# A change to a kernel

A Trainium2 kernel in raw Bass. Each change is traced through the code before it is run; then its result is given, and at the end why.

## The inputs

The reference program's inputs, by name, type and shape:

~~~text
x: float32 [6250, 512]
src: int32 [106250]
dst: int32 [106250]
L0_gnn_Wq: float32 [512, 512]
L0_gnn_bq: float32 [512]
L0_gnn_Wv: float32 [512, 512]
L0_gnn_bv: float32 [512]
L0_gnn_Wg: float32 [512, 512]
L0_gnn_bg: float32 [512]
L0_gnn_gamma: float32 [512]
L0_gnn_beta: float32 [512]
~~~

## The kernel

This version passes the check below. Parts that the changes do not touch are left out, as marked.

~~~python
from contextlib import ExitStack
import numpy as np
import concourse.bass as bass
from concourse import mybir
F32 = mybir.dt.float32
F32R = mybir.dt.float32r
F16 = mybir.dt.float16
BF16 = mybir.dt.bfloat16
I32 = mybir.dt.int32
U32 = mybir.dt.uint32
U16 = mybir.dt.uint16
ALU = mybir.AluOpType
ACT = mybir.ActivationFunctionType
AX = mybir.AxisListType
P = 128
LEAD = 18
BIG = 4096.0
PAIR = 520
# ... lines 19 to 24 left out
def done(n):
    return n + (1 + LEAD)
def freed(n, depth):
    return n + (1 + LEAD - depth)
def build_layer(nc, x, src, dst, Wq, bq, Wv, bv, Wg, bg, gamma, beta, out):
    N, D = x.shape
    E = src.shape[0]
    B = D // P
    TILES = -(-N // P)
    FULL = N // P
    TAIL = N - FULL * P
    CHUNKS = -(-E // P)
    GROUPS = -(-CHUNKS // P)
    GROUP, STAIRS = 9, 4
    HOTS = GROUP - STAIRS
    HIST_TILES = -(-CHUNKS // (3 * GROUP))
    SCALED = HIST_TILES + 4
# ... lines 42 to 44 left out
    PAIRS = 4
# ... lines 46 to 50 left out
    NORM_EPS = 1e-10
    FUSED = 12
    QV_TILES = TILES - FUSED
# ... lines 54 to 67 stand in the diff
    values = nc.dram_tensor("values", [TILES * P, D], F32).ap()
    combined = nc.dram_tensor("gcn_plus_values", [TILES * P, D], F32).ap()
    turned_x = nc.dram_tensor("turned_x", [TILES * P, 2 * D], F32).ap()
    ctx = ExitStack()
    with ctx:
# ... lines 73 to 79 left out
        weights = sb("weights", [P, 4, B, D], F32R)
        gathered = sb("gathered", [P, RING * PAIR], F32R)
        pairs = sb("pairs", [P, PAIRS, PAIR], F32)
        operands = sb("operands", [P, 8, D], F32R)
        stage = sb("stage", [P, 6, D], F32)
        combine = sb("combine", [P, D], F32)
        bias = sb("bias", [P, 2, D], F32)
# ... lines 87 to 94 left out
        ident = sb("ident", [P, P], F32)
# ... lines 96 to 104 left out
        zeros_r = sb("zeros_r", [P, P], F32R)
# ... lines 106 to 110 left out
        moment_sums = sb("moment_sums", [P, 8], F32)
        sums = sb("sums", [P, B, 4], F32R)
# ... lines 113 to 115 left out
        small = sb("small", [P, 16], F32)
        first_node = sb("first_node", [P, TILES], F32)
        ones = sb("ones", [1, P], F32)
# ... lines 119 to 125 stand in the diff
        dst_nat = part(0).bitcast(I32)
        src_nat = part(12).bitcast(I32)
        src_f = part(13)
        dst_i = part(3).bitcast(I32)
        mod_i = part(4).bitcast(I32)
        div_i = part(5).bitcast(I32)
# ... lines 132 to 177 left out
        def plain(ap):
            return ap.bitcast(F32)
# ... lines 180 to 193 left out
        for name in (
            "setup_done", "pads_set", "dst_loaded", "src_loaded", "bias_loaded", "g_x_turned",
            "pair_hi", "pair_split", "factors_ready", "squared", "dst_placed", "own_added", "own_linked", "own_loaded", "combined_stored",
            "combine_loaded", "m_split", "v_kept", "q_biased", "rows_bias_loaded",
            "moment_split", "o_turned", "consts_set", "columns_ready", "undo_ready", "stairs_ready", "bias_summed", "degrees_flat", "degrees_turned", "chunk_indexed", "extra_indexed", "extra_staged",
# ... lines 199 to 205 stand in the diff
            "ranges_turned", "schedule_ready", "dst_staged", "bins_used", "bins_ready", "g_x_split",
            "degrees_summed", "dinv_ready", "chunk_hot",
            "extra_ready", "gcn_summed", "v_summed", "spread_step", "extremes_turned",
# ... lines 209 to 215 left out
        x_loaded = [sem(f"x_loaded{n}") for n in range(3)]
        xt_stored = [sem(f"xt_stored{n}") for n in range(4)]
        v_stored = [sem(f"v_stored{n}") for n in range(3)]
# ... lines 219 to 234 left out
            return seq * PER_TILE + k
        def nth(t):
            return (t + FUSED) % TILES
# ... lines 238 to 257 stand in the diff
            return t % QV_RING if t < QV_TILES else 1 + nth(t) % 2
        def v_stores_before(t):
            return t // QV_RING + (v_slot(t) > 0) * (FUSED // 2) if t < QV_TILES else nth(t) // 2
# ... lines 261 to 265 left out
        def _(sp):
# ... lines 267 to 278 left out
            sp.wait_ge(s["pads_set"], 1)
            last_group(dst, dst_nat, s["dst_loaded"])
            def g_load(t):
                r, n = rows_of(t), x_slot(t)
                if t in (WIDE + 2, WIDE + 3):
                    sp.wait_ge(s["degrees_summed"], 1)
                else:
                    sp.wait_ge(s["g_x_turned"], freed(t, 2 if t < WIDE + 2 else 4))
                sp.dma_start(stage[0:r, n, :], dram_rows(x, t, r)).then_inc(g_x_loaded[n], 16)
            def raw_load(raw, weight, arrived):
                sp.dma_start(raw, weight.rearrange("(k p) n -> p k n", p=P)).then_inc(s[arrived], 16)
# ... lines 290 to 296 left out
            sp.dma_start(bias[:, 0, :], row(bq)).then_inc(s["bias_loaded"], 16)
            sp.dma_start(bias[:, 1, :], row(bv)).then_inc(s["bias_loaded"], 16)
            sp.dma_start(bias_raw, row(bg)).then_inc(s["bias_loaded"], 16)
            def xt_view(t):
                return dram_rows(turned_x, t, P).rearrange("p (l d) -> p l d", d=D)
            def xt_store(t):
                sp.wait_ge(s["g_x_split"], done(t))
                both = plain(operands[:, :, :]).rearrange("p (l n) d -> p l n d", l=2)[:, :, t % 4, :]
                sp.dma_start(xt_view(t), both).then_inc(xt_stored[t % 4], 16)
            def table_store(t):
                sp.wait_ge(s["pair_split"], t + 1)
                sp.dma_start(dram_rows(table, t, P), pairs[:, t % PAIRS, :]).then_inc(pair_stored[t % PAIRS], 16)
            def x_load(t, j):
                sp.wait_ge(s["q_summed"], done(nth(FULL - QV_RING + j)) if t < QV_RING else freed(nth(t), QV_RING))
                both = plain(operands[:, :, :]).rearrange("p (l n) d -> p l n d", l=2)[:, :, 1 + j, :]
                sp.dma_start(both, xt_view(t)).then_inc(x_loaded[j], 16)
# ... lines 313 to 323 left out
            for n in range(4):
                sp.wait_ge(xt_stored[n], 16 * len(range(n, QV_TILES, 4)))
# ... lines 326 to 329 left out
            for n in range(PAIRS):
                sp.wait_ge(pair_stored[n], 16 * len(range(n, TILES, PAIRS)))
            def own_load(seq):
                sp.wait_ge(s["own_added"], freed(seq, 1))
                sp.dma_start(own_rows, dram_rows(table, seq, P)).then_inc(s["own_loaded"], 16)
            def combine_load(seq):
# ... lines 336 to 341 stand in the diff
                sp.wait_ge(o_stored[n % 4], n // 4 * 16)
                sp.wait_ge(s["combined_stored"], n * 16 + 16)
                sp.dma_start(stage[:, 2 + n % 4, :], dram_rows(combined, n, P)).then_inc(oc_loaded[n % 4], 16)
            def out_x_load(n, r):
                sp.wait_ge(s["o_stats2"], freed(n, 2))
                sp.dma_start(stage[0:r, n % 2, :], dram_rows(x, n, r)).then_inc(ox_loaded[n % 2], 16)
            for q in range(-HEAD, STEPS):
                seq, k = q // PER_TILE, q % PER_TILE
                if q >= 0 and k == 2:
                    own_load(seq)
                if q >= 0 and k == 10:
# ... lines 353 to 369 stand in the diff
                for t, at in in_flight(sin_at, TILES, q):
                    if at == 0 and t + 3 < TILES:
                        v_load(3 + t + TILES)
                if q == OUT_AT:
                    sp.wait_ge(s["moment_split"], 8)
                    sp.dma_start(bias[:, 1, :], row(beta)).then_inc(s["rows_bias_loaded"], 16)
# ... lines 376 to 380 left out
            for n in range(4):
                sp.wait_ge(o_stored[n], 16 * len(range(n, TILES, 4)))
        @block.gpsimd
        def _(pool):
# ... lines 385 to 388 left out
            pool.memset(ident[:, :], 0.0).then_inc(s["consts_set"], 1)
# ... lines 390 to 465 left out
        def _(act):
# ... lines 467 to 497 left out
            def stairs(b):
                act.wait_ge(s["bins_used"], freed(b, 2))
                for n in range(STAIRS):
                    last = act.activation(mod_hot[b % 2][:, HOTS + n, :], iota_bf[:, :], ACT.Sign,
                                          bias=column(stair_edge, b * STAIRS + n))
# ... lines 503 to 514 left out
            def q_normalise(t):
                q, st = q_tile(t), stats[:, nth(t) % 3, :]
                act.wait_ge(s["q_scaled"], done(nth(t)))
                act.activation(q, q, ACT.Relu, scale=st[:, 3:4], bias=st[:, 4:5],
                               accum_out=column(row_sum, t)).then_inc(s["q_kept"], 1)
# ... lines 520 to 529 left out
            for t in range(0, TILES):
# ... lines 531 to 548 left out
                if t == 36:
                    act.wait_ge(s["raw_split"], 1 + 2 * B)
# ... lines 551 to 564 left out
            def store_combined(seq):
                act.wait_ge(s["gcn_combined"], done(seq))
                act.dma_start(dram_rows(combined, seq, P), combine[:, 0:D]).then_inc(s["combined_stored"], 16)
            def m_round(g):
# ... lines 569 to 582 stand in the diff
                act.copy(operands[:, 2 * slot, :], turned_banks[slot][:, :]).then_inc(s["o_hi"], 1)
            def o_root(n, j, which):
                st = stats[:, j, :]
                act.wait_ge(s[f"o_stats{which}"], done(n))
                act.activation(operands[:, 5 + n % 2, :], stage[:, 2 + j, :], ACT.Square, bias=st[:, 1:2],
                               accum_out=st[:, 2:3]).then_inc(s[f"o_squared{which}"], 1)
                act.wait_ge(s[f"o_squared{which}"], n + 1)
                act.activation(st[:, 2:3], st[:, 2:3], ACT.Sqrt, bias=ln_eps, scale=1.0 / D)\
                    .then_inc(s[f"o_root{which}"], 1)
            def o_last(n, j, r):
                z = stage[0:r, 2 + j, :]
                act.wait_ge(s["o_final"], done(n))
                act.activation(z, z, ACT.Identity, scale=stats[0:r, j, 3:4], bias=stats[0:r, j, 4:5])\
                    .then_inc(s["o_scaled2"], 1)
                act.wait_ge(s["o_scaled2"], done(n))
                act.dma_start(dram_rows(out, n, r), z).then_inc(o_stored[j], 16)
            for q in range(-HEAD, STEPS + DRAIN):
                seq, k = q // PER_TILE, q % PER_TILE
# ... lines 601 to 607 stand in the diff
                    if at == late(t, 12):
                        q_root(t)
                    if at == late(t, 15):
                        q_normalise(t)
                if q == ANGLES + 2:
                    act.wait_ge(s["angle_ready"], 1)
                    act.activation(cos_sin[:, :], cos_sin[:, :], ACT.Sin).then_inc(s["cos_sin_ready"], 1)
                    act.wait_ge(s["cos_sin_ready"], 1)
                    act.copy(cs[:, :, 0:2], cos_sin[:, :].rearrange("p (t c) -> p t c", c=2)).then_inc(s["cs_rounded"], 1)
                    m_round(0)
                    m_round(1)
                for t, at in in_flight(cos_at, TILES, q):
# ... lines 620 to 632 stand in the diff
                    if at == out_late(n, 10):
                        o_root(n, n % 4, 1)
                    if at == out_late(n, 13):
# ... lines 636 to 639 left out
        def _(dve):
            def linked(name, item, count):
                step = [0]
                def link(ins, apart=False):
                    step[0] += 1
                    ins.then_inc(s[name], 1)
                    if apart:
                        wait_apart(dve, s[name], item * count + step[0])
                    else:
                        dve.wait_ge(s[name], item * count + step[0])
# ... lines 650 to 657 left out
            dve.memset(plain(zeros_r[:, :]), 0.0).then_inc(s["ident_ready"], 1)
            dve.memset(ln_eps, LN_EPS)
            dve.memset(ones[:, :], 1.0).then_inc(s["ident_ready"], 1)
            dve.memset(row_sum[:, :], 0.0)
            dve.wait_ge(s["consts_set"], 3)
            dve.tensor_copy(ident_r[:, :], ident[:, :]).then_inc(s["ident_ready"], 1)
# ... lines 664 to 666 left out
            dve.tensor_tensor(g_lo, raws[0], plain(g_hi), ALU.subtract).then_inc(s["raw_split"], 1)
            def keep_columns(n, ap):
                dve.wait_ge(s["edges_turned"], 2 * n + 1)
                dve.tensor_copy(ap[:, 0:B * P], edge_banks[2 * n][:, :]).then_inc(s["edges_kept"], 1)
                dve.wait_ge(s["edges_turned"], 2 * n + 2)
                dve.tensor_copy(ap[:, B * P:COLS], edge_banks[2 * n + 1][:, 0:COLS - B * P]).then_inc(s["edges_kept"], 1)
# ... lines 673 to 679 left out
            dve.tensor_scalar(stair_edge.rearrange("p (b c) -> p b c", c=STAIRS),
                              dst_mod[:, 0:3 * HIST_TILES * GROUP].rearrange("p (b c) -> p b c", c=GROUP)[:, :, HOTS:GROUP],
                              -1.0, 0.5, ALU.mult, ALU.add).then_inc(s["columns_ready"], 1)
# ... lines 683 to 774 left out
            def bins(b):
# ... lines 776 to 780 left out
                for c in range(HOTS):
                    last = dve.tensor_scalar(mod_hot[half][:, c, :], iota_bf[:, :], column(dst_mod, c0 + c), None,
# ... lines 783 to 790 left out
            def v_keep(t):
                slot = v_slot(t)
# ... lines 793 to 845 left out
            def place_in_tile(seq):
                at = seq % 2 * PER_TILE
                dve.wait_ge(s["dst_staged"], seq + 1)
                dve.tensor_scalar(dst_in_tile[:, at:at + PER_TILE], dst_slots[:, at:at + PER_TILE], float(seq * P), None,
                                  ALU.subtract).then_inc(s["dst_placed"], 1)
            def chunk(seq, k):
# ... lines 852 to 860 left out
                dve.wait_ge(s["chunk_summed"], freed(n, HOT))
# ... lines 862 to 864 left out
            def add_own(seq):
# ... lines 866 to 871 left out
                dve.scalar_tensor_tensor(combine[:, :], lo, column(own_scale, seq), combine[:, :],
                                         ALU.mult, ALU.add).then_inc(s["own_added"], 1)
            def extra_chunks(seq, surplus):
                with dve.If(surplus > 0):
                    with dve.Fori(0, surplus):
# ... lines 877 to 879 left out
                        dve.tensor_scalar(extra_hot[:, :], iota_bf[:, :], extra_dst[:, 0:1],
                                          scale_of(extra_row), ALU.is_equal, ALU.mult).then_inc(s["extra_ready"], 1)
                        dve.reg_add(extras_done, extras_done, 1)
            def combine_tile(seq):
                dve.wait_ge(s["own_added"], done(seq))
                dve.wait_ge(s["gcn_summed"], done(seq))
                dve.scalar_tensor_tensor(combine[:, :], gcn_banks[seq % 2][:, :], column(dinv, seq), combine[:, :],
                                         ALU.mult, ALU.add).then_inc(s["gcn_combined"], 1)
# ... lines 888 to 890 left out
            def spread_extremes():
                dve.wait_ge(s["q_kept"], done(TILES - 1))
                link(dve.tensor_tensor(h, row_sum[:, :], row_sum[:, :], ALU.mult))
                for n, op in enumerate((ALU.max, ALU.min)):
                    link(dve.tensor_reduce(small[:, n:n + 1], h[:, 0:FULL], AX.X, op))
                    link(dve.tensor_tensor(small[0:TAIL, n:n + 1], small[0:TAIL, n:n + 1], h[0:TAIL, FULL:TILES], op))
# ... lines 897 to 911 stand in the diff
                for turn in (TURN_HI, TURN_MID, TURN_LO):
                    link(dve.scalar_tensor_tensor(h, turns, -turn, h, ALU.mult, ALU.add))
                link(dve.tensor_scalar(h, h, 3.1415925, -3.1415925, ALU.min, ALU.max))
                link(dve.tensor_copy(pair[:, :, 1], h))
                link(dve.scalar_tensor_tensor(turns, h, -1.0, h, ALU.mult, ALU.max))
                dve.tensor_scalar(pair[:, :, 0], turns, -1.0, HALF_PI, ALU.mult, ALU.add).then_inc(s["angle_ready"], 1)
            def split_angles():
                dve.wait_ge(s["cs_rounded"], 1)
                dve.tensor_tensor(both_parts[:, :], ident[0:4, 0:2], ident[0:4, 2:4], ALU.add)
                dve.tensor_tensor(cs[:, :, 2:4], pair, plain(cs[:, :, 0:2]), ALU.subtract).then_inc(s["cs_split"], 1)
            def m_split(g):
                f_hi, f_lo, v_hi, v_lo = m_parts(g)
                t, sweep = g % TILES, g // TILES
                dve.wait_ge(s["m_hi"], done(g))
# ... lines 926 to 953 stand in the diff
                                  plain(operands[:, 2 * slot, :]), ALU.subtract).then_inc(s["o_split"], 1)
            def o_norm(n, slot):
                st = stats[:, 4 + slot, :]
# ... lines 957 to 964 left out
                dve.tensor_scalar(st[:, 4:6], pair, st[:, 7:8], None, ALU.mult).then_inc(s["o_norm_ready"], 1)
# ... lines 966 to 968 left out
            def o_mix(n, j):
                z, slot = stage[:, 2 + j, :], n % 2
# ... lines 971 to 1001 left out
            for q in range(-HEAD, STEPS + DRAIN):
# ... lines 1003 to 1011 left out
                    if k == 16:
                        add_own(seq)
# ... lines 1014 to 1020 stand in the diff
                    if at == late(t, 10):
                        q_variance(t)
                    if at == late(t, 13):
                        q_factors(t)
                if q == ANGLES:
# ... lines 1026 to 1030 left out
                if q == ANGLES + 5:
                    split_angles()
                if q == ANGLES + 6:
                    m_split(0)
                    m_split(1)
                for t, at in in_flight(cos_at, TILES, q):
# ... lines 1037 to 1049 stand in the diff
                    if at == 5 and n < FULL:
                        o_split(n + 1, (n + 1) % 2)
                    if at == 5:
# ... lines 1053 to 1060 left out
        def _(pe):
# ... lines 1062 to 1067 left out
            def products(out_ap, pairs, start, stop):
                for n, ((a_hi, a_lo), (b_hi, b_lo)) in enumerate(pairs):
                    pe.matmul(out_ap, a_hi, b_hi, start=start and n == 0, stop=False, skip_group_check=True)
                    pe.matmul(out_ap, a_hi, b_lo, start=False, stop=False, skip_group_check=True)
                    last = pe.matmul(out_ap, a_lo, b_hi, start=False, stop=stop and n == len(pairs) - 1,
# ... lines 1073 to 1076 left out
            def turn_edges(n, source):
                for g in range(GROUPS):
                    last = pe.transpose(edge_banks[2 * n + g // B][:, g % B * P:(g % B + 1) * P],
                                        source[:, g * P:(g + 1) * P], ident[:, :])
                    if g in (B - 1, GROUPS - 1):
                        last.then_inc(s["edges_turned"], 1)
# ... lines 1083 to 1107 left out
            def turn(bank_, x_in, r):
                for b in range(B):
                    last = pe.transpose(bank_[:, b * P:b * P + r], x_in[0:r, b * P:(b + 1) * P], ident[0:r, 0:r])
# ... lines 1111 to 1116 left out
            def bins(b):
# ... lines 1118 to 1120 left out
                for c in range(GROUP):
                    at = UNIT_AT if c < HOTS else STAIR_AT
                    last = pe.matmul(banks[5][:, at:at + TILES], mod_hot[half][:, c, :], div_hot[half][:, c, 0:TILES],
                                     start=False, stop=False, skip_group_check=True)
                last.then_inc(s["bins_used"], 1)
            def g_product(t, n, r, blocks):
                pairs = [((operands[:, t % 4, b * P:b * P + r], operands[:, 4 + t % 4, b * P:b * P + r]),
                          (g_hi[:, b, :], g_lo[:, b, :])) for b in blocks]
                return products(banks[3 + n][0:r, :], pairs, blocks[0] == 0, blocks[-1] == B - 1)
            def x_product(bank_, slot, blocks, which):
                pairs = [((operands[:, slot, b * P:(b + 1) * P], operands[:, 4 + slot, b * P:(b + 1) * P]),
                          (weights[:, which, b, :], weights[:, which + 1, b, :])) for b in blocks]
                return products(bank_[:, :], pairs, blocks[0] == 0, blocks[-1] == B - 1)
            def qv_beside_g(t):
# ... lines 1135 to 1138 left out
                x_product(banks[5], t % 4, range(B), 2).then_inc(s["v_summed"], 1)
                if t > QV_TILES:
                    pe.wait_ge(s["q_biased"], done(nth(t) - 1))
                x_product(banks[0], t % 4, range(B), 0).then_inc(s["q_summed"], 1)
            def g_tile(t, n, r):
# ... lines 1144 to 1146 left out
                pe.wait_ge(s["g_kept"], freed(t, 2))
# ... lines 1148 to 1168 left out
            def chunk(seq, k):
                hi, lo = halves(row_ring[k % RING])
                if k == 0:
                    pe.wait_ge(s["gcn_combined"], freed(seq, 2))
# ... lines 1173 to 1177 left out
            def end_tile(seq, surplus):
                with pe.If(surplus > 0):
                    with pe.Fori(0, surplus):
# ... lines 1181 to 1184 left out
                                  skip_group_check=True)
                        pe.matmul(gcn_banks[seq % 2][:, :], extra_hot[:, :], lo, start=False, stop=False,
                                  skip_group_check=True).then_inc(s["extra_summed"], 1)
# ... lines 1188 to 1195 stand in the diff
                        pe.wait_ge(s["g_kept"], done(FULL))
                    if t == 2:
                        pe.wait_ge(s["setup_done"], 1)
                    if t >= QV_RING:
                        pe.wait_ge(s["v_kept"], freed(nth(t), QV_RING))
                        pe.wait_ge(s["q_biased"], freed(nth(t), QV_RING))
                    x_product(banks[2 + j], 1 + j, [0, 1], 2)
                if at == 1:
                    x_product(banks[2 + j], 1 + j, [2, 3], 2).then_inc(s["v_summed"], 1)
                if at == 2:
                    if t == 0:
                        pe.wait_ge(s["v_kept"], done(FUSED - 1))
                    x_product(banks[5 + j], 1 + j, [0, 1], 0)
                if at == 3:
                    x_product(banks[5 + j], 1 + j, [2], 0)
                if at == 4:
# ... lines 1212 to 1223 stand in the diff
                r = rows_of(t)
                f_hi, f_lo, v_hi, v_lo = m_parts(g)
                f, v = (f_hi[0:r], f_lo[0:r]), (v_hi[0:r], v_lo[0:r])
                for b in blocks:
                    f_b = f[0][:, b * P:(b + 1) * P], f[1][:, b * P:(b + 1) * P]
                    if sweep == 0 and b == 0:
# ... lines 1230 to 1234 left out
                    last = products(banks[3 + b][:, :], [(f_b, v)], False, False)
                return last
            def m_begin(sweep):
                if sweep == 0:
# ... lines 1239 to 1252 stand in the diff
                if at == 0:
                    pe.wait_ge(s["m_split"], done(g))
                if at < 3:
                    last = m_products(g, ([0, 1], [2], [3])[at])
                    if at == 2:
                        last.then_inc(s["m_summed"], 1)
            def turn_sums():
                pe.wait_ge(s["sums_kept"], 1)
                for b in range(B):
                    last = pe.matmul(banks[2][:, 2 * b:2 * b + 2], sum_rows[:, b * P:(b + 1) * P], both_parts[:, :],
                                     start=True, stop=True)
                last.then_inc(s["sums_turned"], 1)
            def o_turn(n, slot):
                pe.wait_ge(s["o_split"], freed(n, 2))
                pe.wait_ge(s["o_norm_ready"], freed(n, 2))
                turn(turned_banks[slot], q_tile(n), P).then_inc(s["o_turned"], 1)
            def o_pairs(slot, blocks):
                hi, lo = operands[:, 2 * slot, :], operands[:, 2 * slot + 1, :]
                return [(hi[:, b * P:(b + 1) * P], lo[:, b * P:(b + 1) * P]) for b in blocks]
            def o_norms(n, slot, b):
                both = turned_banks[slot]
                (hi, lo), = o_pairs(slot, [b])
                pe.matmul(both[:, 0:4], hi, sums[:, b, :], start=b == 0, stop=False, skip_group_check=True)
# ... lines 1276 to 1282 stand in the diff
                slot = n % 2
                if at == 0:
                    if n < FULL:
                        o_turn(n + 1, (n + 1) % 2)
                    pe.wait_ge(s["o_split"], done(n))
                    pe.wait_ge(s["o_stats1"], freed(n, 2))
                    for b in (0, 1):
                        o_product(0, slot, [b])
                        o_norms(n, slot, b)
                if at in (1, 2):
                    o_product(0, slot, [at + 1])
                    last = o_norms(n, slot, at + 1)
# ... lines 1295 to 1300 stand in the diff
                if at == 5:
                    o_product(1, slot, [3]).then_inc(s["o_products"], 1)
            for q in range(-HEAD, STEPS + DRAIN):
                seq, k = q // PER_TILE, q % PER_TILE
                for t, at in in_flight(qv_at, QV_TILES, q):
                    qv_step(t, at)
                if q == ANGLES:
                    turn_extremes()
                if q == ANGLES + 1:
                    spread_factor()
                if q == COS_AT:
# ... lines 1312 to 1318 stand in the diff
                for t, at in in_flight(sin_at, TILES, q):
                    m_step(1, t, at)
# ... lines 1321 to 1327 stand in the diff
                    pe.wait_ge(s["q_biased"], done(FUSED - 1))
                if 0 <= q < STEPS:
                    if k == AHEAD:
# ... lines 1331 to 1349 left out
~~~

## The check

Each version is built for the chip and then run in the instruction-level simulator with its race detector on. The run must end, and the outputs must be finite and agree with the reference within bounds. A version can fail by a data race, a semaphore race, a deadlock, NaN or inf, wrong values, a read of memory that it has not written, or a refusal by the build. The simulator fills memory that was never written with NaN and refuses most reads of bytes that still belong to an earlier tile. The race detector takes semaphore waits and drains, with what follows from them, as order. Queue order serves between TensorE's matmuls and transposes, except in the row-tile case below; on another engine it does not order a compute instruction's write after an earlier compute instruction's read, whatever the distance. It also counts as data races, when nothing orders them, two engines on one PSUM bank and 32-partition quadrant, reads included; two matmuls from different row tiles of one tiling mode into one bank and quadrant; and two Pool instructions in which different Q7 cores both read or both write the same 16 partitions, the cores being counted from each operand's start partition. A wait on an engine's compute instruction covers its earlier compute instructions. Most reads of SBUF or PSUM bytes last written under another tensor's name are refused, padding included.

## Change 1, to the kernel above

~~~diff
--- before.py
+++ after.py
@@ -54,14 +54,16 @@
     QV_RING = 3
     STEPS = TILES * PER_TILE
     HEAD, DRAIN = 6 * QV_RING, 24
-    LAST_QV = 6 * (QV_TILES - 1 - QV_RING)
-    ANGLES = LAST_QV + 9
+    SPLIT_QV = QV_TILES - QV_RING
+    SPLIT_AT = 6 * (SPLIT_QV - QV_RING)
+    ANGLES = SPLIT_AT + 3 * (QV_RING - 1) + 8
     COS_AT = ANGLES + 7
     COS_END = COS_AT + 10 * (TILES - 1) // 3 + 3
-    SIN_AT = COS_END + 6
+    SIN_AT = COS_END + 2
     SIN_END = SIN_AT + 3 * (TILES - 1) + 3
-    OUT_AT = SIN_END + 6
-    assert B == 4 and TAIL and FULL == 48 and SCALED < QV_TILES and OUT_AT + 7 * FULL < STEPS
+    OUT_AT = SIN_END + 3
+    OUT_STEPS = STEPS - 10 - OUT_AT
+    assert B == 4 and TAIL and FULL == 48 and SCALED < QV_TILES and OUT_STEPS >= 7 * FULL
     assert 3 * GROUP * HIST_TILES <= COLS and 3 * STAIRS * HIST_TILES <= D and CHUNKS + PER_TILE <= COLS
     assert PER_TILE % RING == 0 and PER_TILE % HOT == 0
     table = nc.dram_tensor("scaled_g", [TILES * P, PAIR], F32).ap()
@@ -119,7 +121,7 @@
         banks = [bank(f"bank{n}") for n in range(8)]
         gcn_banks = banks[0:2]
         edge_banks = banks[6], banks[7], banks[0], banks[6]
-        sum_rows = stage[0:4, 2, :]
+        sum_rows = pairs[0:4, 3, 0:D]
         turned_banks = banks[2], banks[7]
         ln_eps = small[:, 15:16]
         part = lambda n, w=COLS: nodes[:, n * COLS:n * COLS + w]
@@ -199,7 +201,7 @@
             "chunk_summed", "extra_landed", "extra_summed", "raw_rounded",
             "g_summed", "g_x_hi", "g_kept", "degrees_kept", "root_taken",
             "gcn_combined", "q_summed", "q_rect", "q_stats", "q_root", "q_scaled",
-            "q_kept", "angle_ready", "cos_sin_ready", "m_summed", "m_hi", "moment_ready",
+            "q_kept", "angle_ready", "cos_sin_ready", "m_summed", "m_hi", "cos_taken", "cos_taken_act", "moment_fixed",
             "moment_hi", "sums_kept", "sums_turned", "cs_rounded", "o_products", "o_hi", "o_norm_ready", "o_stats1", "o_squared1", "o_squared2",
             "o_final", "o_scaled2", "dve_chain", "edges_f", "ident_ready", "raw_split",
             "edges_turned", "edges_kept", "limits_ready", "limits_turned", "ranges_ready",
@@ -238,20 +240,25 @@
         def q_tile(t):
             return tile_of(nodes, nth(t))
         def qv_at(t):
-            return 6 * (t - QV_RING)
+            return 6 * (t - QV_RING) if t < SPLIT_QV else SPLIT_AT + 3 * (t - SPLIT_QV)
         def cos_at(t):
             return COS_AT + 10 * t // 3
         def sin_at(t):
             return SIN_AT + 3 * t
         def out_at(n):
-            return OUT_AT + 7 * n
+            return OUT_AT + OUT_STEPS * n // FULL
         def out_late(n, at):
             return at if n < FULL else at + max(0, STEPS - 7 - out_at(FULL))
+        SPLIT_TILE = {4: 13, 6: 15, 7: 2, 9: 3, 10: 4, 12: 5, 13: 6, 15: 7}
         def late(t, at):
-            return at - 2 - at // 3 if t == QV_TILES - 1 and at > 4 else at
+            if t >= SPLIT_QV:
+                return SPLIT_TILE[at]
+            return min(at, SPLIT_AT + SPLIT_TILE[at] - qv_at(t))
         def m_parts(g):
             slot = g % 4
-            return [operands[:, 4 * slot + n, :] if slot < 2 else weights[:, slot, n, :] for n in range(4)]
+            return [weights[:, slot, n, :] if slot < 2 else operands[:, 4 * slot - 8 + n, :] for n in range(4)]
+        def moment_weights(which, part, b):
+            return weights[:, 2 - 2 * which + part, b, :]
         def m_values(g):
             return stage[:, g % 4, :] if g % 4 < 2 else pairs[:, g % 4 - 1, 0:D]
         def v_slot(t):
@@ -336,6 +343,8 @@
                 sp.wait_ge(s["combined_stored"], seq * 16)
                 sp.dma_start(combine[:, :], dram_rows(values, seq, P)).then_inc(s["combine_loaded"], 16)
             def v_load(g):
+                if g < TILES:
+                    sp.wait_ge(v_stored[v_slot(g)], 16 * (v_stores_before(g) + 1))
                 sp.wait_ge(s["m_split"], freed(g, 4))
                 sp.dma_start(m_values(g), dram_rows(values, g % TILES, P)).then_inc(mv_loaded[g % 4], 16)
             def combined_load(n):
@@ -353,17 +362,16 @@
                     sp.wait_ge(v_stored[v_slot(seq)], 16 * (v_stores_before(seq) + 1))
                     combine_load(seq)
                 for t, at in in_flight(qv_at, QV_TILES, q):
-                    if at == 4 and t + QV_RING < QV_TILES:
+                    if at == 4 and t < SPLIT_QV:
                         x_load(t + QV_RING, t % QV_RING)
                 if q == ANGLES:
-                    for t in (FULL - 1, FULL, QV_TILES - 3, QV_TILES - 2, QV_TILES - 1):
-                        sp.wait_ge(v_stored[v_slot(t)], 16 * (v_stores_before(t) + 1))
+                    for g in range(3):
+                        v_load(g)
+                if q == ANGLES + 8:
                     sp.wait_ge(s["v_kept"], done(TILES - 1))
                     sp.wait_ge(s["q_biased"], done(TILES - 1))
                     sp.dma_start(bias[:, 1, :], row(bg)).then_inc(s["rows_bias_loaded"], 16)
                     sp.dma_start(bias[:, 0, :], row(gamma)).then_inc(s["rows_bias_loaded"], 16)
-                    for g in range(3):
-                        v_load(g)
                 for t, at in in_flight(cos_at, TILES, q):
                     if at == 0:
                         v_load(3 + t)
@@ -569,14 +577,18 @@
                 f_hi, _, v_hi, _ = m_parts(g)
                 t, sweep = g % TILES, g // TILES
                 act.wait_ge(s["m_summed"], freed(g, 4))
+                if g == 2:
+                    act.wait_ge(s["v_summed"], done(TILES - 1))
                 act.copy(f_hi, q_tile(t))
                 act.wait_ge(mv_loaded[g % 4], g // 4 * 16 + 16)
                 act.activation(v_hi, m_values(g), ACT.Copy, scale=column(cos_sin, t * 2 + sweep))\
                     .then_inc(s["m_hi"], 1)
-            def moments_hi(sweep):
-                for b in range(B):
-                    act.wait_ge(s["moment_ready"], 4 * sweep + b + 1)
-                    act.copy(weights[:, 2 * sweep, b, :], stage[:, 2 + b, :]).then_inc(s["moment_hi"], 1)
+            def take_cosines(b):
+                act.wait_ge(s["m_summed"], done(FULL))
+                act.copy(stage[:, 2 + b, :], banks[3 + b][:, :]).then_inc(s["cos_taken_act"], 1)
+            def moment_hi(sweep, b):
+                act.wait_ge(s["moment_fixed"], 4 * sweep + b + 1)
+                act.copy(moment_weights(sweep, 0, b), stage[:, 2 + b, :]).then_inc(s["moment_hi"], 1)
             def o_round(n, slot):
                 act.wait_ge(s["o_turned"], done(n))
                 act.wait_ge(s["o_products"], freed(n, 2))
@@ -601,7 +613,7 @@
                 if 0 < q < STEPS and seq > 0 and k == 6:
                     store_combined(seq - 1)
                 for t, at in in_flight(qv_at, QV_TILES, q):
-                    if at == 6:
+                    if at == (6 if t < SPLIT_QV else SPLIT_TILE[6]):
                         v_store(t)
                     if at == late(t, 9):
                         q_rectify(t)
@@ -620,13 +632,18 @@
                     if at == 1:
                         m_round(2 + t)
                 if q == COS_END:
-                    moments_hi(0)
+                    take_cosines(1)
+                    take_cosines(3)
+                for b in range(B):
+                    if q == COS_END + 10 + b:
+                        moment_hi(0, b)
                 for t, at in in_flight(sin_at, TILES, q):
                     if at == 1 and t + 2 < TILES:
                         m_round(2 + t + TILES)
                 if q == SIN_END:
-                    moments_hi(1)
                     o_round(0, 0)
+                    for b in range(B):
+                        moment_hi(1, b)
                 for n, at in in_flight(out_at, TILES, q):
                     if at == 3 and n < FULL:
                         o_round(n + 1, (n + 1) % 2)
@@ -897,15 +914,15 @@
                 dve.tensor_scalar(small[:, 1:2], small[:, 1:2], -1.0, None, ALU.mult).then_inc(s["spread_step"], 1)
             def scale_angles():
                 dve.wait_ge(s["extremes_turned"], 1)
-                link(dve.tensor_reduce(small[0:1, 2:3], banks[3][0:1, 0:P], AX.X, ALU.max))
-                link(dve.tensor_reduce(small[0:1, 3:4], banks[3][0:1, P:2 * P], AX.X, ALU.max))
+                link(dve.tensor_reduce(small[0:1, 2:3], banks[6][0:1, 0:P], AX.X, ALU.max))
+                link(dve.tensor_reduce(small[0:1, 3:4], banks[6][0:1, P:2 * P], AX.X, ALU.max))
                 link(dve.tensor_tensor(small[0:1, 4:5], small[0:1, 2:3], small[0:1, 3:4], ALU.add))
                 link(dve.tensor_scalar(small[0:1, 4:5], small[0:1, 4:5], 4.0, None, ALU.mult))
                 link(dve.reciprocal(small[0:1, 5:6], small[0:1, 4:5]))
                 dve.tensor_scalar(small[0:1, 6:7], small[0:1, 5:6], PI, None, ALU.mult).then_inc(s["spread_step"], 1)
             def reduce_angles():
                 dve.wait_ge(s["factor_spread"], 1)
-                link(dve.tensor_copy(small[:, 7:8], banks[2][:, 0:1]))
+                link(dve.tensor_copy(small[:, 7:8], banks[5][:, 0:1]))
                 link(dve.tensor_scalar(h, h, small[:, 7:8], None, ALU.mult))
                 link(dve.tensor_scalar(turns, h, 1.0 / (2 * PI), ROUND, ALU.mult, ALU.add))
                 link(dve.tensor_scalar(turns, turns, ROUND, None, ALU.subtract))
@@ -926,28 +943,33 @@
                 dve.tensor_tensor(f_lo, q_tile(t), plain(f_hi), ALU.subtract)
                 dve.scalar_tensor_tensor(v_lo, m_values(g), column(cos_sin, t * 2 + sweep),
                                          plain(v_hi), ALU.mult, ALU.subtract).then_inc(s["m_split"], 1)
-            def moments(sweep):
-                dve.wait_ge(s["m_summed"], done(sweep * TILES + FULL))
+            def take_cosines(b):
+                dve.wait_ge(s["m_summed"], done(FULL))
+                dve.tensor_copy(stage[:, 2 + b, :], banks[3 + b][:, :]).then_inc(s["cos_taken"], 1)
+            def keep_sums():
+                dve.tensor_copy(sum_rows, banks[7][0:4, :]).then_inc(s["sums_kept"], 1)
+            def split_sums():
                 dve.wait_ge(s["rows_bias_loaded"], 32)
-                if sweep == 0:
-                    dve.tensor_copy(sum_rows, banks[7][0:4, :]).then_inc(s["sums_kept"], 1)
-                    dve.wait_ge(s["sums_turned"], 1)
-                    link(dve.tensor_copy(moment_sums[:, :], banks[2][:, 0:8]))
-                    split_sums = moment_sums[:, :].rearrange("p (b c) -> p b c", c=2)
-                    link(dve.tensor_copy(sums[:, :, 0:2], split_sums))
-                    link(dve.tensor_tensor(sums[:, :, 2:4], split_sums, plain(sums[:, :, 0:2]), ALU.subtract))
-                    link(dve.tensor_scalar(moment_sums[:, :], moment_sums[:, :], -1.0, None, ALU.mult))
-                else:
-                    dve.wait_ge(s["moment_split"], 4)
-                for b in range(B):
-                    at = 2 * b + sweep
-                    dve.scalar_tensor_tensor(stage[:, 2 + b, :], bias[:, 1, :], moment_sums[:, at:at + 1],
-                                             banks[3 + b][:, :], ALU.mult, ALU.add).then_inc(s["moment_ready"], 1)
-                for b in range(B):
-                    dve.wait_ge(s["moment_hi"], 4 * sweep + b + 1)
-                    dve.tensor_tensor(weights[:, 2 * sweep + 1, b, :], stage[:, 2 + b, :],
-                                      plain(weights[:, 2 * sweep, b, :]), ALU.subtract)\
-                        .then_inc(s["moment_split"], 1)
+                dve.wait_ge(s["sums_turned"], 1)
+                link(dve.tensor_copy(moment_sums[:, :], banks[2][:, 0:8]))
+                by_block = moment_sums[:, :].rearrange("p (b c) -> p b c", c=2)
+                link(dve.tensor_copy(sums[:, :, 0:2], by_block))
+                link(dve.tensor_tensor(sums[:, :, 2:4], by_block, plain(sums[:, :, 0:2]), ALU.subtract))
+                link(dve.tensor_scalar(moment_sums[:, :], moment_sums[:, :], -1.0, None, ALU.mult))
+            def fix_cosines(b):
+                dve.wait_ge(s["cos_taken"], 2)
+                dve.wait_ge(s["cos_taken_act"], 2)
+                dve.scalar_tensor_tensor(stage[:, 2 + b, :], bias[:, 1, :], moment_sums[:, 2 * b:2 * b + 1],
+                                         stage[:, 2 + b, :], ALU.mult, ALU.add).then_inc(s["moment_fixed"], 1)
+            def take_sines(b):
+                dve.wait_ge(s["m_summed"], done(TILES + FULL))
+                dve.wait_ge(s["moment_split"], 4)
+                dve.scalar_tensor_tensor(stage[:, 2 + b, :], bias[:, 1, :], moment_sums[:, 2 * b + 1:2 * b + 2],
+                                         banks[3 + b][:, :], ALU.mult, ALU.add).then_inc(s["moment_fixed"], 1)
+            def moment_lo(sweep, b):
+                dve.wait_ge(s["moment_hi"], 4 * sweep + b + 1)
+                dve.tensor_tensor(moment_weights(sweep, 1, b), stage[:, 2 + b, :],
+                                  plain(moment_weights(sweep, 0, b)), ALU.subtract).then_inc(s["moment_split"], 1)
             def o_split(n, slot):
                 dve.wait_ge(s["o_hi"], done(n))
                 dve.tensor_tensor(operands[:, 2 * slot + 1, :], turned_banks[slot][:, :],
@@ -1014,7 +1036,7 @@
                 if q == STEPS:
                     combine_tile(FULL)
                 for t, at in in_flight(qv_at, QV_TILES, q):
-                    if at == 4:
+                    if at == (4 if t < SPLIT_QV else SPLIT_TILE[4]):
                         v_keep(t)
                     if at == late(t, 7):
                         q_bias(t)
@@ -1037,13 +1059,31 @@
                     if at == 1:
                         m_split(2 + t)
                 if q == COS_END:
-                    moments(0)
+                    take_cosines(0)
+                    take_cosines(2)
+                if q == COS_END + 3:
+                    keep_sums()
+                if q == COS_END + 7:
+                    split_sums()
+                for b in range(B):
+                    if q == COS_END + 9 + b:
+                        fix_cosines(b)
+                    if q == COS_END + 13 + b:
+                        moment_lo(0, b)
                 for t, at in in_flight(sin_at, TILES, q):
                     if at == 1 and t + 2 < TILES:
                         m_split(2 + t + TILES)
                 if q == SIN_END:
-                    moments(1)
+                    take_sines(0)
+                    take_sines(1)
+                if q == SIN_END + 1:
+                    take_sines(2)
+                    take_sines(3)
+                if q == SIN_END + 2:
                     o_split(0, 0)
+                for b in range(B):
+                    if q == SIN_END + 3 + b // 2:
+                        moment_lo(1, b)
                 if q == OUT_AT + 2:
                     dve.wait_ge(s["rows_bias_loaded"], 48)
                 for n, at in in_flight(out_at, TILES, q):
@@ -1188,8 +1228,25 @@
                         pe.reg_add(extras_done, extras_done, 1)
                 pe.matmul(gcn_banks[seq % 2][:, 0:8], zero_bf[:, :], zero_bf[:, 0:8], start=False, stop=True,
                           skip_group_check=True).then_inc(s["gcn_summed"], 1)
+            def split_qv_step(t, at):
+                j = t % QV_RING
+                if at == 0:
+                    pe.wait_ge(x_loaded[j], t // QV_RING * 16 + 16)
+                    pe.wait_ge(s["q_biased"], freed(nth(t), QV_RING))
+                if at in (0, 1, 2):
+                    last = x_product(banks[5 + j], 1 + j, ([0, 1], [2], [3])[at], 0)
+                if at == 2:
+                    last.then_inc(s["q_summed"], 1)
+                if at == 9:
+                    pe.wait_ge(s["v_kept"], freed(nth(t), QV_RING))
+                if at in (9, 10, 11):
+                    last = x_product(banks[2 + j], 1 + j, ([0, 1], [2], [3])[at - 9], 2)
+                if at == 11:
+                    last.then_inc(s["v_summed"], 1)
             def qv_step(t, at):
                 j = t % QV_RING
+                if t >= SPLIT_QV:
+                    return split_qv_step(t, at)
                 if at == 0:
                     pe.wait_ge(x_loaded[j], t // QV_RING * 16 + 16)
                     if t == 1:
@@ -1212,12 +1269,12 @@
                     x_product(banks[5 + j], 1 + j, [3], 0).then_inc(s["q_summed"], 1)
             def turn_extremes():
                 pe.wait_ge(s["spread_step"], 1)
-                pe.matmul(banks[3][0:1, 0:P], small[:, 0:1], ident[:, :], start=True, stop=True)
-                pe.matmul(banks[3][0:1, P:2 * P], small[:, 1:2], ident[:, :], start=True, stop=True)\
+                pe.matmul(banks[6][0:1, 0:P], small[:, 0:1], ident[:, :], start=True, stop=True)
+                pe.matmul(banks[6][0:1, P:2 * P], small[:, 1:2], ident[:, :], start=True, stop=True)\
                     .then_inc(s["extremes_turned"], 1)
             def spread_factor():
                 pe.wait_ge(s["spread_step"], 2)
-                pe.matmul(banks[2][:, 0:1], ones[:, :], small[0:1, 6:7], start=True, stop=True)\
+                pe.matmul(banks[5][:, 0:1], ones[:, :], small[0:1, 6:7], start=True, stop=True)\
                     .then_inc(s["factor_spread"], 1)
             def m_products(g, blocks):
                 t, sweep = g % TILES, g // TILES
@@ -1239,14 +1296,14 @@
                     pe.wait_ge(s["v_kept"], done(TILES - 1))
                     pe.wait_ge(s["q_biased"], done(TILES - 1))
                     pe.wait_ge(s["cs_split"], 1)
-                else:
-                    pe.wait_ge(s["moment_ready"], 4)
                 pe.wait_ge(s["m_split"], done(sweep * TILES))
                 if sweep == 0:
-                    pe.matmul(banks[7][:, :], zeros_r[:, :], operands[:, 2, :], start=True, stop=False,
+                    pe.matmul(banks[7][:, :], zeros_r[:, :], m_parts(0)[2], start=True, stop=False,
                               skip_group_check=True)
                 for b in range(B):
-                    pe.matmul(banks[3 + b][:, :], zeros_r[:, :], operands[:, 4 * sweep + 2, :],
+                    if sweep == 1:
+                        pe.wait_ge(s["cos_taken_act" if b % 2 else "cos_taken"], b // 2 + 1)
+                    pe.matmul(banks[3 + b][:, :], zeros_r[:, :], m_parts(sweep * TILES)[2],
                               start=True, stop=False, skip_group_check=True)
             def m_step(sweep, t, at):
                 g = t + sweep * TILES
@@ -1276,7 +1333,7 @@
                 return pe.matmul(both[:, 0:2], lo, sums[:, b, 0:2], start=False, stop=b == B - 1,
                                  skip_group_check=True)
             def o_product(which, slot, blocks):
-                pairs = [(f, (weights[:, 2 * which, b, :], weights[:, 2 * which + 1, b, :]))
+                pairs = [(f, (moment_weights(which, 0, b), moment_weights(which, 1, b)))
                          for b, f in zip(blocks, o_pairs(slot, blocks))]
                 return products(banks[3 + 2 * slot + which][:, :], pairs, blocks[0] == 0, blocks[-1] == B - 1)
             def out_step(n, at):
@@ -1295,6 +1352,8 @@
                     if at == 2:
                         last.then_inc(s["o_normed"], 1)
                 if at == 3:
+                    if n == 0:
+                        pe.wait_ge(s["moment_split"], 8)
                     o_product(1, slot, [0, 1])
                 if at == 4:
                     o_product(1, slot, [2])
@@ -1312,7 +1371,7 @@
                     m_begin(0)
                 for t, at in in_flight(cos_at, TILES, q):
                     m_step(0, t, at)
-                if q == COS_END:
+                if q == COS_END + 5:
                     turn_sums()
                 if q == SIN_AT:
                     m_begin(1)
@@ -1321,7 +1380,8 @@
                 if q == SIN_END:
                     o_turn(0, 0)
                 if q == OUT_AT:
-                    pe.wait_ge(s["moment_split"], 8)
+                    pe.wait_ge(s["moment_split"], 4)
+                    pe.wait_ge(s["moment_fixed"], 8)
                 for n, at in in_flight(out_at, TILES, q):
                     out_step(n, at)
                 if q == 0:
~~~

### Trace

1. Hunks in order:
- Constants: SPLIT_QV, SPLIT_AT; new ANGLES, SIN_AT, OUT_AT, OUT_STEPS.
- `sum_rows` moves from stage slot 2 to `pairs[0:4, 3, 0:D]`.
- Semaphores: `moment_ready` becomes `moment_fixed`; `cos_taken` and `cos_taken_act` are new.
- `qv_at`, `out_at`, `late`, SPLIT_TILE; `m_parts` slots 0,1 in `weights`, 2,3 in `operands`; `moment_weights`.
- SP: `v_load` waits on `v_stored` per tile; the first three loads come at ANGLES, bias reloads at ANGLES+8.
- ACT: `v_summed` wait in `m_round(2)`, `take_cosines`, `moment_hi`.
- DVE: angle reads from banks 6 and 5; moments cut into steps.
- PE: `split_qv_step`, banks 6 and 5 for the extremes, changed waits in `m_begin` and the output start.

2. Numbers. FULL=48 with a tail gives TILES=49, QV_TILES=37, SPLIT_QV=34, SPLIT_AT=186, ANGLES=200, COS_AT=207, COS_END=370, SIN_AT=372, SIN_END=519, OUT_AT=522. PER_TILE stands in a left-out line; 18 fits the old assert (536+336=872<882) and gives OUT_STEPS=350, at least 336. `out_at(48)` is 872 in both versions. `out_at(47)` is 864 against 865, and `store_combined(47)` comes at q=870 and needs only `gcn_combined`. The position of `combined_load` is left out; nothing printed shows that one step closing a cycle.

3. Q chain of the last tiles. Starts: tile 33 at 180, 34 at 186, 35 at 189, 36 at 192. `q_bias`: 187, 188, 191, 194. Does tile 34 overtake tile 33? `late(33,9)=min(9,9)` gives 189, equal to 34's 189; variance 190 and 190, root 191 and 191, factors 192 and 192, normalise 193 and 193. Ties, never an inversion. `in_flight` is left out, but the old constants also tied (tile 35 root at 204, tile 36 root at 204). Tile 36 normalises at 199, before ANGLES.

4. V after Q. V products run at 195-197, 198-200 and 201-203, keeps at 199, 202, 205, stores at 201, 204, 207. Is x overwritten first? `x_load` stops at `t < SPLIT_QV`, so the last load targets tile 36 and waits for tile 33's Q, which for an unsplit tile follows its V. Tile 34 (j=1) uses Q bank 6 and V bank 3; 35 uses 7 and 4; 36 uses 5 and 2. V waits `v_kept` freed(nth(t),3) and Q waits `q_biased` freed(nth(t),3), so each bank was drained.

5. `turn_extremes` at 200 writes bank 6. Its last reader, `q_bias(34)`, precedes `q_kept` done(48), which `spread_step` follows. `spread_factor` in bank 5 follows likewise. Banks 3 and 2, still holding V, are avoided.

6. `m_round(0)` and `(1)` at 202 write `weights[:,0]` and `[:,1]`, the Q weights. The last Q read is at q=194 and reaches ACT through `q_summed`, `q_biased`, `q_kept`, `angle_ready`. V still reads weights 2,3, untouched. Do slots 2,3 overwrite x under V(36)? `if g == 2: act.wait_ge(s["v_summed"], done(TILES - 1))` precedes the first write to operands; slot 3 follows on ACT and DVE's parts follow `m_hi`. Closed.

7. `v_load(0..2)` at 200 write stage 0, stage 1, pairs 1 while V of 35 and 36 is still to be kept. Does `v_keep` write stage 0 or 1? Its lines are left out. `g_load` fills stage 0 to 3 while fused tiles use `v_slot` 1 and 2, which is consistent with a base above the x slots but does not prove it. The DRAM side is visible: tile 0 waits `v_stored[0]`>=16, tile 1 `v_stored[1]`>=112, tile 2 `v_stored[2]`>=112, the same formula that guards `combine_load`. Tiles 34, 35, 36 get their own waits before loading. The earlier PE reads of stage are covered by SP's `q_summed` waits, since matmuls complete in program order by the Trainium skill's TensorE page. Pairs were drained by the `pair_stored` waits.

8. Bias reload at 208 waits `v_kept` and `q_biased` done(48), the last keep being at 205. SP is not blocked for anything those need: the x loads and v loads 0 to 3 precede. No cycle.

9. COS_END. DVE copies banks 3 and 5, ACT 4 and 6, both after `m_summed` done(48). The zeroing in `m_begin(1)` waits b=0 `cos_taken`>=1, b=1 `cos_taken_act`>=1, b=2 `cos_taken`>=2, b=3 `cos_taken_act`>=2. Each matches the copy of that bank, so neither a PSUM collision nor lost cosines. The copies write stage 2 to 5, possibly V staging: the v stores of 34, 35, 36 were waited for before their v loads, whose products lie under `m_summed`. Closed.

10. Sums. `keep_sums` at 373 reads bank 7 after DVE's own `m_summed` wait. Does sweep 1 touch bank 7? Its zeroing and the sum branch are `sweep == 0` only. `turn_sums` at 375 waits `sums_kept`; `split_sums` at 377 waits `sums_turned`. Before that, DVE needs only `m_hi(51)` from ACT, which needs `m_summed` of 47: no cycle. `sum_rows` in pairs slot 3 is disjoint from `m_values` (1,2). The place of `own_rows` is left out, so a clash cannot be shown.

11. `m_begin(1)` reads `m_parts(49)[2]`, slot 1, `weights[:,1,2,:]`, written by round 49 in the cosine loop (t=47) and guarded by `m_split` done(49). `m_begin(0)` reads `weights[:,0,2,:]` after `m_split` done(0). Written, finite.

12. Cosine moments. `fix_cosines` at 379-382 waits both copy counters at 2, hi at 380-383, lo at 383-386, into weights 2,3, idle since V ended. Sine moments: `take_sines` waits `m_summed` done(97) and `moment_split` 4, so stage 2 to 5 have been read. ACT then writes weights 0 after `moment_fixed` 5 to 8, hence after every sweep product and after DVE's own splits.

13. Output start. ACT's `o_round(0,0)` at 519 waits for PE's `o_turn(0,0)`, which writes bank 2; the read of bank 2 in `split_sums` is ordered by later `m_split` waits. PE at 522 waits `moment_split`>=4 and `moment_fixed`>=8 before writing banks 3 and 4, so `take_sines` has read 3 to 6. The sine product at step 3 waits `moment_split`>=8; the last split is at DVE step 523 and needs only hi copies issued at 519. SP's beta load waits the same 8, after every read of bg. Operands 0 and 1 are rewritten after `o_turned`, which follows all sweep products.

14. Weighing. No printed line gives a fault. The riskiest new access is the operand overwrite by `m_round(2)` while V may still read x, closed by the `v_summed` wait; next the zeroing of banks 3 to 6, closed by the two copy counters. What remains are hidden placements, namely V staging, `own_rows`, and the `combined_load` step. The forecast is that the version passes.

Verdict before the run: it passes the check (chance of passing: 77 in 100).

### Result

The version passed the check. It also gave the right result on a Trainium2 chip.

## Why change 1 passed

A near version deadlocked:

~~~text
DeadlockException: Deadlock detected!
simulate(): machine quiescent with 47 timeline(s) still parked — deadlock:
  core 0 I-10521: parked on SemWait { wait: SyncWait { sync_type: semaphore, id: 233, ant_name: Some("mv_loaded0"), wait_mode: sem_ge_imm, wait_value: Some(16), wait_reg: None }, receive_overhead_ns: 8 }
  core 0 I-14635: parked on SemWait { wait: SyncWait { sync_type: semaphore, id: 151, ant_name: Some("m_hi"), wait_mode: sem_ge_imm, wait_value: Some(19), wait_reg: None }, receive_overhead_ns: 7 }
[cut]
~~~

From that version to this one:

~~~diff
--- before.py
+++ after.py
@@ -344,4 +344,6 @@
                 sp.dma_start(combine[:, :], dram_rows(values, seq, P)).then_inc(s["combine_loaded"], 16)
             def v_load(g):
+                if g < TILES:
+                    sp.wait_ge(v_stored[v_slot(g)], 16 * (v_stores_before(g) + 1))
                 sp.wait_ge(s["m_split"], freed(g, 4))
                 sp.dma_start(m_values(g), dram_rows(values, g % TILES, P)).then_inc(mv_loaded[g % 4], 16)
@@ -363,13 +365,12 @@
                     if at == 4 and t < SPLIT_QV:
                         x_load(t + QV_RING, t % QV_RING)
-                if q == ANGLES + 4:
-                    for t in (FULL - 1, FULL, QV_TILES - 3, QV_TILES - 2, QV_TILES - 1):
-                        sp.wait_ge(v_stored[v_slot(t)], 16 * (v_stores_before(t) + 1))
+                if q == ANGLES:
+                    for g in range(3):
+                        v_load(g)
+                if q == ANGLES + 8:
                     sp.wait_ge(s["v_kept"], done(TILES - 1))
                     sp.wait_ge(s["q_biased"], done(TILES - 1))
                     sp.dma_start(bias[:, 1, :], row(bg)).then_inc(s["rows_bias_loaded"], 16)
                     sp.dma_start(bias[:, 0, :], row(gamma)).then_inc(s["rows_bias_loaded"], 16)
-                    for g in range(3):
-                        v_load(g)
                 for t, at in in_flight(cos_at, TILES, q):
                     if at == 0:
~~~

The easiest place to break is the order on ACT around the V stores. ACT itself issues the stores of tiles 34, 35 and 36 at q = 201, 204 and 207, but runs `m_round(0)` and `m_round(1)` at `ANGLES + 2` = 202.

In the near version SP, at 204, first waits for `v_stored` of `QV_TILES - 2` and `QV_TILES - 1` among others, and only then calls `v_load(0)`. ACT stops at 202 on `mv_loaded[0]` >= 16, so it never reaches the stores of tiles 35 and 36. SP therefore never loads. The message names both results: `mv_loaded0` at 16 (likely ACT in `m_round(0)`) and `m_hi` at 19 = `done(0)` (likely DVE in `m_split(0)`). SP's own wait is not in the printed part.

This version issues `v_load(0)` to `v_load(2)` at 200. `sp.wait_ge(v_stored[v_slot(g)], 16 * (v_stores_before(g) + 1))` asks only for tiles 0, 1 and 2 there (16, 112, 112). `v_load(3)` comes at 207, and ACT's next round, `m_round(2)`, which reads what `v_load(2)` brought, at 208, after the store of tile 36.

The passing kernel had the bundle too, but its last store came at 204 and its first round at 209. The rule is from code and message: an in-order engine cannot wait for what its own later instruction enables.

The trace in hindsight. Step 7 decided it most nearly: it found that the first three loads wait only for tiles 0, 1 and 2. It checked that as data order, though, and never set ACT's 202 round against its stores at 204 and 207; step 8's "No cycle" covers only the bias reload.

Step 10 is false in "DVE needs only m_hi(51)": before `split_sums` at 377 DVE also runs `m_split(52)` at 376, whose `m_round(52)` needs `m_summed` of tile 48. No cycle follows, since the cosine sweep is then finished.

Step 5 is wrong that bank 3 still holds V: `v_keep(34)` drains it at DVE step 199, before the extremes of step 200. Only bank 2, which takes tile 36's V from 201, is still needed. The choice of banks 6 and 5 is safe either way.

Step 2's PER_TILE of 18 is a guess. V staging in step 7, the place of `own_rows` in step 10 and the step of `combined_load` rested on left-out lines; the pass shows no fault there for this run.

To carry over. When a schedule moves one engine's first consumer ahead of stores that the same engine issues later, check that the loads feeding that consumer wait only for stores already issued, not for a bundle that includes the last ones.
